# A change to a kernel

A Trainium2 kernel in raw Bass. Each change is traced through the code before it is run; then its result is given, and at the end why.

## The inputs

The reference program's inputs, by name, type and shape:

~~~text
r_strength: float32 [512, 4, 4]
r_x: float32 [512, 256]
L0_rec_er_W1: float32 [256, 256]
L0_rec_er_b1: float32 [256]
L0_rec_er_g1: float32 [256]
L0_rec_er_be1: float32 [256]
L0_rec_er_W2: float32 [2048, 256]
L0_rec_er_b2: float32 [2048]
L0_rec_ei_W1: float32 [256, 256]
L0_rec_ei_b1: float32 [256]
L0_rec_ei_g1: float32 [256]
L0_rec_ei_be1: float32 [256]
L0_rec_ei_W2: float32 [2048, 256]
L0_rec_ei_b2: float32 [2048]
L0_rec_Wq_r: float32 [512, 512]
L0_rec_bq_r: float32 [512]
L0_rec_Wq_i: float32 [512, 512]
L0_rec_bq_i: float32 [512]
L0_rec_Wk_r: float32 [512, 512]
L0_rec_bk_r: float32 [512]
L0_rec_Wk_i: float32 [512, 512]
L0_rec_bk_i: float32 [512]
L0_rec_Wv_r: float32 [512, 512]
L0_rec_bv_r: float32 [512]
L0_rec_Wv_i: float32 [512, 512]
L0_rec_bv_i: float32 [512]
L0_rec_Wo_r: float32 [512, 512]
L0_rec_bo_r: float32 [512]
L0_rec_Wo_i: float32 [512, 512]
L0_rec_bo_i: float32 [512]
L0_rec_int_Wr: float32 [4, 512, 512]
L0_rec_int_Wi: float32 [4, 512, 512]
L0_rec_meas_Mr: float32 [512, 512]
L0_rec_meas_Mi: float32 [512, 512]
L0_rec_post_W: float32 [512, 512]
L0_rec_post_b: float32 [512]
L0_rec_post_g: float32 [512]
L0_rec_post_be: float32 [512]
~~~

## The kernel

This version passes the check below. Parts that the changes do not touch are left out, as marked.

~~~python
from contextlib import ExitStack
import concourse.bass as bass
from concourse import mybir
ALU = mybir.AluOpType
ACT = mybir.ActivationFunctionType
AX = mybir.AxisListType
F32 = mybir.dt.float32
F32R = mybir.dt.float32r
BF16 = mybir.dt.bfloat16
P = 128
B, IN, HID, D, N, OUT, H = 512, 256, 256, 512, 4, 512, 8
HALVES = 2
HB = B // HALVES
BT = B // P
KH = HID // P
KD = D // P
C = H // 2
G = HB // 32
BANKS = 8
SLOTS = 3
SLOT = 2048
SOFTMAX_AT = 2
SPLITS = 4
DW = 3
AHEAD = 2
TINY = 1e-37
EPS = 1e-5
SCALE = (D // H) ** -0.5
def timeline():
    steps = [("enc",), ("encT",)]
    for h in range(HALVES):
        steps += [("nodes", h, 0)]
        steps += [("nodes", h, 1)]
        if h:
            steps += [("cosines", h - 1, KD - 1)]
        steps += [("k", h, 0)]
        if h:
            steps += [("super", h - 1, KD - 1)]
        steps += [("q", h, 0)]
        if h:
            steps += [("square", h - 1), ("norm", h - 1), ("rnorm", h - 1)]
        steps += [("k", h, 1), ("q", h, 1)]
        steps += [("score", h, 0), ("k", h, 2), ("q", h, 2), ("score", h, 1), ("k", h, 3), ("q", h, 3), ("score", h, 2)]
        steps += [("value", h, 0, 0), ("score", h, 3)]
        steps += [("value", h, 0, g) for g in range(1, G)]
        steps += [("value", h, 1, g) for g in range(SOFTMAX_AT)]
        steps += [("softmax", h)]
        steps += [("value", h, 1, g) for g in range(SOFTMAX_AT, G)]
        steps += [("mix", h, gp) for gp in range(G // 2)]
        steps += [("attn_out", h, 0), ("attn_out", h, 1)]
        for et in range(KD):
            steps += [("inter", h, et, 0)]
            if et:
                steps += [("cosines", h, et - 1)]
            steps += [("inter", h, et, 1)]
            if et:
                steps += [("super", h, et - 1)]
    return steps + [("cosines", 1, KD - 1), ("meas", 0), ("super", 1, KD - 1), ("amp", 0), ("square", 1), ("meas", 1),
                    ("norm", 1), ("amp", 1), ("rnorm", 1), ("post", 0), ("post", 1)]
def tiles_of(step):
    s, a = step[0], step[1:]
    if s == "enc":
        return [(("enc", b), "enc_sum", 1) for b in range(BT)]
    if s == "encT":
        return [(("encT", b), "h_ready", 4) for b in range(BT)]
    if s == "nodes":
        return [(("nodes", *a, n, dp), "s_lo_ready", 2) for n in range(N) for dp in range(2)]
    if s in ("k", "q"):
        k = 2 if s == "k" else 4
        return [(("qk", *a, np_, s + p), sem, k) for np_ in range(2) for p, sem in (("r", "qk_by_act"), ("i", "qk_by_dve"))]
    if s == "score":
        return [(("score", *a, g), "sq_ready", 1) for g in range(G)]
    if s == "value":
        return [(("value", *a), "vi_ready" if a[1] else "vr_ready", 1)]
    if s == "mix":
        return [(("mix", *a, c), "mix_by_dve" if c % 2 else "mix_by_act", 4) for c in range(C)]
    if s == "attn_out":
        return [(("attn_out", *a, et, ri), "ai_ready" if ri else "ar_ready", 1) for et in range(KD) for ri in range(2)]
    if s == "inter":
        return [(("inter", *a, 0), "rr_ready", 1), (("inter", *a, 1), "rr_ready", 1), (("inter", *a, 2), "i_ready", 1)]
    if s == "norm":
        return [(("norm", *a), "norm_read", 1)]
    if s == "meas":
        out = []
        for op in range(2):
            out += [(("meas", *a, op, 0), "mrr_ready", 1), (("meas", *a, op, 1), "mrr_ready", 1), (("meas", *a, op, 2), "mi_ready", 1)]
        return out
    if s == "post":
        return [(("post", *a, bt), "post_sum", 1) for bt in range(HB // P)]
    return []
def loads_of(step):
    s, a = step[0], step[1:]
    if s == "nodes":
        return [("W2", a[1], 0), ("W2", a[1], 1)]
    if s == "k":
        return [("Wqk", a[1])]
    if s == "value" and a[2] == 0:
        return [("Wv", a[1])]
    if s == "attn_out" and a[1] == 0:
        return [("Wo", 0), ("Wo", 1)]
    if s == "inter":
        return [("Wint", a[1], a[2])]
    if s == "meas" and a[0] == 0:
        return [("M", 0), ("M", 1)]
    if s == "post" and a[0] == 0:
        return [("Wp",)]
    return []
def build(nc, out, xT, w1, w2r, w2i, wqk, wvr, wvi, wor, woi, wint, mr, mi, wp, cols, rows, ident, mask, strength):
    steps = timeline()
    number, emptied, counts = {}, {}, {}
    last_tile = {}
    for st in steps:
        for key, sem, k in tiles_of(st):
            number[key] = len(number)
            counts[sem] = counts.get(sem, 0) + k
            emptied[number[key]] = (sem, counts[sem])
            last_tile[st] = number[key]
    loads, load_at = [], {}
    for st in steps:
        for ld in loads_of(st):
            key = (st, ld)
            load_at[key] = len(loads)
            loads.append([st, ld])
    last_use = []
    for st, ld in loads:
        if ld[0] == "Wo":
            last_use.append(("attn_out", st[1], 1))
        else:
            last_use.append(st)
    splits, split_at = [], {}
    for st, ld in loads:
        if st[0] in ("k", "value"):
            for j in range(2):
                split_at[(st, j)] = len(splits)
                if st[0] == "k":
                    last = number[("qk", st[1], st[2], 1, "qi" if j else "ki")]
                else:
                    last = number[("value", st[1], st[2], G - 1)]
                splits.append((st, ld, j, last))
    splits_half = len(splits) // HALVES
    assert splits_half % SPLITS == 0
    units, unit_at = [], {}
    for st in steps:
        if st[0] == "inter" or st == ("meas", 0):
            for op in range(2 if st[0] == "meas" else 1):
                unit_at[(st, op)] = len(units)
                tile = ("meas", 1, op, 2) if st[0] == "meas" else (*st, 2)
                units.append((st, op, number[tile]))
    with ExitStack() as ctx:
        def sb(name, shape, dt=F32):
            return ctx.enter_context(nc.sbuf_tensor(name, shape, dt))
        ps = [ctx.enter_context(nc.psum_tensor(f"bank{i}", [P, 512], F32)) for i in range(BANKS)]
        sems = {}
        def sem(name):
            if name not in sems:
                sems[name] = ctx.enter_context(nc.semaphore(name))
            return sems[name]
        ring = sb("ring", [P, SLOTS, SLOT])
        regions = (("X", [P, 12288]),
                   ("Y", [P, 8192]),
                   ("T", [P, 72 * 256]),
                   ("dw", [P, DW, 1024]))
        with ExitStack() as first:
            X, Y, T, dw = (first.enter_context(nc.sbuf_tensor(n, shape, F32)) for n, shape in regions)
        Xs, Ys, Ts, dws = (sb(n + "_split", shape, F32R) for n, shape in regions)
        hT = sb("hT", [P, 2, KH, B])
        sq = sb("sq", [P, 2, 512])
        diag = sb("diag", [P, G, 32])
        col = sb("col", [P, cols.shape[1]])
        ncol = sb("ncol", [P, C])
        idn = sb("idn", [P, P])
        msk = sb("msk", [P, 32])
        ones = sb("ones", [P, 2])
        small = sb("small", [P, 40])
        rnorm = sb("rnorm", [P, 2 * HALVES])
        ssum0 = sb("ssum0", [P, KD, HB])
        Q = T[:, 0:8192].rearrange("p (u h v q) -> p u h v q", u=2, h=2, v=2)
        K = [T[:, x * 256:x * 256 + 2048].rearrange("p (h q) -> p h q", h=2) for x in (44, 32)]
        A = X[:].rearrange("p (r k n b) -> p r k n b", r=3, k=KD, n=N)
        S = [z[:, 0:8192].rearrange("p (e k q) -> p e k q", e=2, k=KD) for z in (Ys, Xs)]
        S_node = [z[:, 0:8192].rearrange("p (e k g n b) -> p e k n g b", e=2, k=KD, g=G, n=N) for z in (Ys, Xs)]
        split_ring = [z.rearrange("p (s f) -> p s f", s=2) for z in
                      (Xs[:, 8192:10240], Xs[:, 10240:12288], Ts[:, 56 * 256:64 * 256], dws[:, 1:3, :].rearrange("p a f -> p (a f)"))]
        MX = Y[:].rearrange("p (r c q) -> p r c q", r=2, c=C)
        def A_rows(r, k, rh):
            return A[:, r, k, :, rh * P:(rh + 1) * P].rearrange("p n (g b) -> p n g b", g=4)
        def t(kb, size):
            return T[:, kb * 256:kb * 256 + size]
        V = t(0, 8192).rearrange("p (g c f) -> p g c f", g=G, c=C)
        PR = t(32, 4096).rearrange("p (u q b) -> p u q b", u=4, q=32)
        sm = [t(48 + j, 256) for j in range(8)]
        st_bc = t(0, 4096).rearrange("p (s b) -> p s b", s=16)
        yq = [Y[:, j * 2048:(j + 1) * 2048] for j in range(4)]
        RI2 = [[z.rearrange("p (r n b) -> p r n b", r=2, n=N) for z in half]
               for half in ((yq[0], yq[1], yq[2], t(16, 2048)), (yq[0], yq[1], t(16, 2048), yq[0]))]
        zsq2 = [[z.rearrange("p (r q) -> p r q", r=2) for z in half]
                for half in ((yq[3], yq[3], yq[3], t(24, 2048)), (yq[2],) * KD)]
        n2 = t(32, 1024)
        y0 = t(36, 1024)
        y2 = t(40, 1024)
        pr = t(24, 3072).rearrange("p (r k b) -> p r k b", r=2, k=6)
        cc = t(36, 1536).rearrange("p (k b) -> p k b", k=6)
        prod = t(24, 2048).rearrange("p (r n b) -> p r n b", r=2, n=N)
        U = t(44, 2048).rearrange("p (r n b) -> p r n b", r=2, n=N)
        Efl = T[:, 52 * 256:54 * 256].bitcast(BF16).rearrange("p (n b) -> p n b", n=N)
        Eij = T[:, 56 * 256:59 * 256].bitcast(BF16).rearrange("p (k b) -> p k b", k=6)
        Wt, W1, W2 = (t(x, 1024).rearrange("p (n b) -> p n b", n=N) for x in (59, 24, 28))
        SUP2 = [z.rearrange("p (r k b) -> p r k b", r=2, k=KD) for z in (t(64, 2048), yq[3])]
        xs = t(0, 1024).rearrange("p (k b) -> p k b", k=2)
        w1s = t(4, 1024).rearrange("p (e k o) -> p e k o", e=2, k=2)
        b1s = t(8, 512)
        hs = t(10, 2048).rearrange("p (u f) -> p u f", u=BT)
        hn = t(18, 2048).rearrange("p (u f) -> p u f", u=BT)
        stat = t(26, 48).rearrange("p (u e s) -> p u e s", u=BT, e=2)
        aggr = t(27, 16).rearrange("p (u e s) -> p u e s", u=BT, e=2)
        ev = [t(28 + j, 8).rearrange("p (u e) -> p u e", u=BT) for j in range(4)]
        ssq = t(24, 2048).rearrange("p (r q) -> p r q", r=2)
        ssq1 = [z.rearrange("p (k b) -> p k b", k=KD) for z in (sq[:].rearrange("p u f -> p (u f)"), t(36, 1024))]
        MRI2 = [X[:, j * 2048:(j + 1) * 2048].rearrange("p (r o b) -> p r o b", r=2, o=KD) for j in (0, 1)]
        msq2 = [z.rearrange("p (r q) -> p r q", r=2) for z in (X[:, 4096:6144], t(24, 2048))]
        m22 = [X[:, 6144:7168], t(40, 1024)]
        my2 = [X[:, 7168:8192], t(44, 1024)]
        amp2 = [X[:, 8192:9216], X[:, 9216:10240]]
        ssum2 = [ssum0[:], X[:, 11264:12288].rearrange("p (k b) -> p k b", k=KD)]
        prow = t(16, 1536).rearrange("p (j f) -> p j f", j=3)
        pos = t(0, 2048).rearrange("p (u f) -> p u f", u=BT)
        pon = t(8, 2048).rearrange("p (u f) -> p u f", u=BT)
        bcol = {}
        at = 0
        for name, k in (("b2r", 16), ("b2i", 16), ("bqr", 4), ("bqi", 4), ("bkr", 4), ("bki", 4), ("bvr", 4),
                        ("bvi", 4), ("bor", 4), ("boi", 4), ("gr", 2), ("ber", 2), ("gi", 2), ("bei", 2)):
            bcol[name] = at
            at += k
        def bias(name, j, lo=0, hi=P):
            return col[lo:hi, bcol[name] + j:bcol[name] + j + 1]
        def slot(st, ld):
            return ring[:, load_at[(st, ld)] % SLOTS, :]
        def unit(*key):
            return dw[:, place(unit_at[key]), :]
        def place(n):
            return turn(n) % DW
        def turn(n):
            st = units[n][0]
            return n - unit_at[(("inter", st[1] if st[0] == "inter" else HALVES - 1, 0, 0), 0)]
        def split(st, j):
            return split_ring[split_at[(st, j)] % SPLITS]
        def split_free(eng, n):
            h = n // splits_half
            if n % splits_half >= SPLITS:
                eng.wait_ge(sem("tile_full"), splits[n - SPLITS][3] + 1)
            elif h:
                full(eng, ("inter", h - 1, KD - 1, 1, 2))
                if n % SPLITS == 2:
                    superposed(eng, KD * h)
        def split_source(n):
            st, ld, j, _ = splits[n]
            return slot(st, ld)[:, j * 1024:(j + 1) * 1024]
        def split_before(st):
            s, a = st[0], st[1:]
            base = a[0] * splits_half if len(a) else 0
            if s == "nodes" and a[1] == 1:
                return base + 2
            if s == "q":
                return base + 2 * (a[1] + 2)
            if s == "value" and a[1] == 0 and a[2] in (0, 1):
                return base + splits_half
            return 0
        def bank(key):
            return ps[number[key] % BANKS][:, :]
        def full(eng, key):
            eng.wait_ge(sem("tile_full"), number[key] + 1)
        def read_of(eng, key):
            s, n = emptied[number[key]]
            eng.wait_ge(sem(s), n)
        NV, NA, NP, NR = 18, 3, 7, 3
        sup_index = lambda h, et: h * KD + et
        def superposed(eng, tiles):
            eng.wait_ge(sem("sup_v"), NV * tiles)
            eng.wait_ge(sem("sup_p"), NP * tiles)
            eng.wait_ge(sem("sup_r"), NR * tiles)
        def unit_vectors_used(eng, q):
            eng.wait_ge(sem("sup_v"), NV * q + 10)
            eng.wait_ge(sem("sup_p"), NP * q + 1)
        def weighted(eng, dst, k, up):
            o = (0, 3, 5)[k - 1]
            s_ij = st_bc[:, k:k + 5 * (3 - k) + 1:5, :] if up else st_bc[:, 4 * k:4 * k + 5 * (3 - k) + 1:5, :]
            return eng.tensor_tensor(dst[:, k:N] if up else dst[:, 0:N - k], cc[:, o:o + N - k, :], s_ij, ALU.mult)
        def weighted_sum(eng, h, et, r, name, before):
            z = prod[:, r]
            eng.tensor_tensor(z, RI2[h][et][:, r], Wt[:], ALU.mult).then_inc(sem(name), 1)
            eng.wait_ge(sem(name), before + 1)
            eng.tensor_tensor(z[:, 0:2], z[:, 0:2], z[:, 2:4], ALU.add).then_inc(sem(name), 1)
            eng.wait_ge(sem(name), before + 2)
            eng.tensor_tensor(SUP2[h][:, r, et], z[:, 0], z[:, 1], ALU.add).then_inc(sem(name), 1)
        def m_parts(eng, h, op):
            rr = sq[:, op, :].rearrange("p (o b) -> p o b", o=2)
            R, I = (MRI2[h][:, r, 2 * op:2 * op + 2, :] for r in range(2))
            read_of(eng, ("meas", h, op, 1))
            eng.tensor_tensor(I, rr, R, ALU.add).then_inc(sem("m_sum_ready"), 1)
            eng.wait_ge(sem("m_sum_ready"), 2 * h + op + 1)
            eng.tensor_tensor(R, rr, R, ALU.subtract).then_inc(sem("mr_ready"), 1)
        def ssum(eng, h, et):
            ks = slice(0, KD) if et is None else slice(et, et + 1)
            s2 = ssum2[h]
            if h:
                full(eng, ("inter", h, KD - 1, 1, 2))
                superposed(eng, sup_index(h, et) + 1)
            eng.tensor_tensor(s2[:, ks], SUP2[h][:, 0, ks], SUP2[h][:, 1, ks], ALU.add).then_inc(sem("ssum_ready"), 1)
        block = ctx.enter_context(nc.Block())
        @block.sync
        def _(sp):
            sp.dma_start(w1s, w1).then_inc(sem("in_enc"), 16)
            sp.dma_start(b1s, rows[0:1, 0:512].to_broadcast([P, 512])).then_inc(sem("in_b1"), 16)
            sp.dma_start(col[:], cols).then_inc(sem("in_const"), 16)
            sp.dma_start(idn[:], ident).then_inc(sem("in_const"), 16)
            sp.dma_start(msk[:], mask).then_inc(sem("in_const"), 16)
            src = {"W2": lambda e, np_: (w2r, w2i)[e][:, np_, :], "Wqk": lambda c: wqk[:, c, :],
                   "Wv": lambda r: (wvr, wvi)[r], "Wo": lambda r: (wor, woi)[r],
                   "Wint": lambda et, np_: wint[:, et, np_, :], "M": lambda r: (mr, mi)[r], "Wp": lambda: wp}
            for n, (st, ld) in enumerate(loads):
                if n >= SLOTS:
                    if last_use[n - SLOTS][0] in ("k", "value"):
                        sp.wait_ge(sem("w_lo_ready"), split_at[(last_use[n - SLOTS], 1)] + 1)
                    elif loads[n - SLOTS][1][0] == "W2":
                        _, h, e = loads[n - SLOTS][0]
                        full(sp, ("nodes", h, e, 2 * loads[n - SLOTS][1][2] + 1, 1))
                    else:
                        sp.wait_ge(sem("tile_full"), last_tile[last_use[n - SLOTS]] + 1)
                    if last_use[n - SLOTS][0] == "inter":
                        sp.wait_ge(sem("dw_ready"), max(v for k, v in unit_at.items() if k[0] == last_use[n - SLOTS]) + 1)
                sp.dma_start(ring[:, n % SLOTS, :], src[ld[0]](*ld[1:])).then_inc(sem(f"slot{n % SLOTS}"), 16)
        @block.tensor
        def _(pe):
            seen = set()
            def begin(key):
                n = number[key]
                if n >= BANKS:
                    s, k = emptied[n - BANKS]
                    pe.wait_ge(sem(s), k)
            def products(dst, lhs, rhs, start, stop):
                for n, (x, y) in enumerate(((0, 0), (0, 1), (1, 0))):
                    mm = pe.matmul(dst, lhs[x], rhs[y], start=start and n == 0, stop=stop and n == 2)
                return mm
            def norm(h):
                key = ("norm", h)
                begin(key)
                pe.wait_ge(sem("supsq_ready"), h + 1)
                for bt in range(2):
                    for k in range(KD):
                        mm = pe.matmul(bank(key)[:, 2 * bt:2 * bt + 2], ssq1[h][:, k, bt * P:(bt + 1) * P], ones[:, 0:2],
                                       start=k == 0, stop=k == KD - 1)
                mm.then_inc(sem("tile_full"), 1)
            def measure(h, op, q, ks, w):
                if q == 2 and h == 0:
                    pe.wait_ge(sem("dw_ready"), unit_at[(("meas", 0), op)] + 1)
                for k in ks:
                    for o in range(2):
# ... lines 358 to 362 left out
                        mm = pe.matmul(bank(("meas", h, op, q))[:, o * HB:(o + 1) * HB], lhs, rhs,
                                       start=k == 0 and o == 0, stop=k == KD - 1 and o == 1)
                if KD - 1 in ks:
                    mm.then_inc(sem("tile_full"), 1)
            def weights(st, ld):
                n = load_at[(st, ld)]
                if n not in seen:
                    seen.add(n)
                    pe.wait_ge(sem(f"slot{n % SLOTS}"), 16 * (n // SLOTS + 1))
                return slot(st, ld)
            for st in steps:
                s, a = st[0], st[1:]
                if s == "enc":
# ... lines 376 to 383 left out
                        mm.then_inc(sem("tile_full"), 1)
# ... lines 385 to 392 left out
                        mm.then_inc(sem("tile_full"), 1)
# ... lines 394 to 406 left out
                            mm.then_inc(sem("tile_full"), 1)
# ... lines 408 to 421 left out
                                mm.then_inc(sem("tile_full"), 1)
# ... lines 423 to 432 left out
                        mm.then_inc(sem("tile_full"), 1)
                if s == "value":
# ... lines 435 to 437 left out
                    for k in range(KD):
                        first = ("value", h, e, 0)
                        if g == 0 and k % 2 == 0:
                            pe.wait_ge(sem("w_lo_ready"), split_at[(first, k // 2)] + 1)
                        w = split(first, k // 2).rearrange("p s (k f) -> p s k f", k=2)
                        mm = products(bank(key), [S[x][:, e, k, g * P:(g + 1) * P] for x in range(2)],
                                      [w[:, x, k % 2, :] for x in range(2)], k == 0, k == KD - 1)
                    mm.then_inc(sem("tile_full"), 1)
# ... lines 446 to 460 left out
                        mm.then_inc(sem("tile_full"), 1)
# ... lines 462 to 474 left out
                            mm.then_inc(sem("tile_full"), 1)
                if s == "inter":
# ... lines 477 to 481 left out
                    for q in range(3):
# ... lines 483 to 493 left out
                        mm.then_inc(sem("tile_full"), 1)
                if s == "norm":
                    norm(*a)
                if s == "meas":
                    (h,) = a
# ... lines 499 to 524 left out
                        mm.then_inc(sem("tile_full"), 1)
        @block.scalar
        def _(act):
# ... lines 528 to 530 left out
            for st in steps:
                s, a = st[0], st[1:]
                while split_done < split_before(st):
# ... lines 534 to 536 left out
                    act.wait_ge(sem(f"slot{k % SLOTS}"), 16 * (k // SLOTS + 1))
                    act.activation(split_ring[n % SPLITS][:, 0], split_source(n), ACT.Copy).then_inc(sem("w_hi_ready"), 1)
                    split_done += 1
                if s == "enc":
# ... lines 541 to 562 left out
                if s == "k":
                    h, c = a
                    if h and c == 0:
                        unit_vectors_used(act, sup_index(h - 1, KD - 1))
                    u = c % 2
# ... lines 568 to 574 left out
                if s == "q":
                    h, c = a
                    if h == 0 and c == 0:
                        act.wait_ge(sem("ncol_ready"), 1)
                    if h and c < 2:
                        superposed(act, KD * h)
                        if c:
                            act.wait_ge(sem("supsq_ready"), h)
                    u = c % 2
                    for np_ in range(2):
# ... lines 585 to 592 left out
                if s == "score":
                    h, c = a
                    if h and c == 0:
                        act.wait_ge(sem("r_ready"), 2 * KD * h)
                        read_of(act, ("norm", h - 1))
                    for g in range(G):
                        i = (h * C + c) * G + g
# ... lines 600 to 602 left out
                        act.activation(sq[:, i % 2, :], bank(("score", h, c, g)), ACT.Square).then_inc(sem("sq_ready"), 1)
                if s == "value" and a[1] == 0:
                    h, e, g = a
                    key = ("value", h, 0, g)
# ... lines 607 to 633 left out
                if s == "inter":
                    h, et, np_ = a
                    i = 2 * sup_index(h, et) + np_
                    for q in range(2):
# ... lines 638 to 644 left out
                        else:
                            if np_ == 0 and sup_index(h, et) >= 3:
                                superposed(act, sup_index(h, et) - 2)
                            dst = RI2[h][et][:, 0, 2 * np_:2 * np_ + 2, :]
                        act.activation(dst, bank(("inter", h, et, np_, q)).rearrange("p (n b) -> p n b", n=2), ACT.Copy).then_inc(sem("rr_ready"), 1)
                if s == "cosines":
                    h, et = a
                    q = sup_index(h, et)
                    RI = RI2[h][et]
# ... lines 654 to 664 left out
                    act.activation(y2, y0, ACT.Square).then_inc(sem("sup_a"), 1)
                if s == "square":
                    (h,) = a
                    superposed(act, KD * (h + 1))
                    act.activation(ssq[:], SUP2[h].rearrange("p r k b -> p r (k b)"), ACT.Square).then_inc(sem("norm_a"), 1)
                if s == "rnorm":
                    (h,) = a
                    act.wait_ge(sem("norm_v"), 4 * h + 1)
                    act.activation(small[:, 12:14], small[:, 10:12], ACT.Abs_reciprocal_sqrt).then_inc(sem("norm_a"), 1)
                if s == "meas":
                    (h,) = a
                    for op in range(2):
                        for q in range(2):
                            key = ("meas", h, op, q)
                            full(act, key)
                            if q == 0 and h == 0:
                                act.wait_ge(sem("r_ready"), 2 * KD * HALVES)
                            if q == 0 and h == 1:
                                act.wait_ge(sem("mr_ready"), op + 1)
                            dst = sq[:, op, :].rearrange("p (o b) -> p o b", o=2) if q == 0 else MRI2[h][:, 0, 2 * op:2 * op + 2, :]
# ... lines 685 to 687 left out
                    if h:
                        act.wait_ge(sem("supsq_ready"), h + 1)
                    act.activation(msq2[h], MRI2[h].rearrange("p r o b -> p r (o b)"), ACT.Square).then_inc(sem("amp_a"), 1)
                if s == "amp":
# ... lines 692 to 697 left out
                    act.activation(small[:, 20 + 2 * h:22 + 2 * h], small[:, 16 + 2 * h:18 + 2 * h], ACT.Abs_reciprocal_sqrt).then_inc(sem("post_a"), 1)
                    for bt in range(2):
                        i = 2 * h + bt
                        if bt:
                            act.wait_ge(sem("post_v"), h + 1)
                        else:
                            act.wait_ge(sem("post_p"), 2 * h + 2)
                        act.activation(pos[:, i, :], pon[:, i, :], ACT.Gelu).then_inc(sem("post_a"), 1)
                        act.wait_ge(sem("post_a"), 3 * h + bt + 2)
                        act.dma_start(out[i * P:(i + 1) * P, :], pos[:, i, :]).then_inc(sem("outs"), 16)
            act.wait_ge(sem("outs"), 16 * BT)
        @block.vector
        def _(dve):
            done = {}
            def mark(ins, name):
                done[name] = done.get(name, 0) + 1
                ins.then_inc(sem(name), 1)
                return done[name]
            def step(ins, name):
                dve.wait_ge(sem(name), mark(ins, name))
            def refine(y, x, y_, name, tmp):
                step(dve.tensor_tensor(tmp, y_, y_, ALU.mult), name)
                step(dve.scalar_tensor_tensor(tmp, tmp, -0.5, x, ALU.mult, ALU.mult), name)
                return dve.scalar_tensor_tensor(y, tmp, 1.5, y_, ALU.add, ALU.mult)
            def rnorms(h):
                full(dve, ("norm", h))
                dve.tensor_copy(small[:, 34:36], bank(("norm", h))[:, 0:4:2]).then_inc(sem("norm_read"), 1)
                dve.wait_ge(sem("norm_read"), h + 1)
                step(dve.tensor_scalar(small[:, 10:12], small[:, 34:36], 1e-8, None, ALU.add), "norm_v")
                dve.wait_ge(sem("norm_a"), 2 * h + 2)
                step(refine(rnorm[:, 2 * h:2 * h + 2], small[:, 10:12], small[:, 12:14], "norm_v", small[:, 34:36]), "norm_v")
            dve.memset(ones[:], 1.0).then_inc(sem("ones_ready"), 1)
            dve.wait_ge(sem("in_b1"), 16)
            dve.wait_ge(sem("in_const"), 48)
            dve.tensor_scalar(ncol[:], col[:, bcol["bqr"]:bcol["bqr"] + 4], -1.0, None, ALU.mult).then_inc(sem("ncol_ready"), 1)
            for st in steps:
                s, a = st[0], st[1:]
                if s == "enc":
                    for b in range(BT):
                        full(dve, ("enc", b))
                        dve.tensor_tensor(hs[:, b, :], bank(("enc", b)), b1s, ALU.add).then_inc(sem("enc_sum"), 1)
                        dve.wait_ge(sem("enc_sum"), b + 1)
                        for e in range(2):
                            mark(dve.bn_stats(stat[:, b, e, :], hs[:, b, e * HID:(e + 1) * HID]), "enc_v")
                    dve.wait_ge(sem("enc_v"), done["enc_v"])
                    for b in range(BT):
                        for e in range(2):
                            mark(dve.bn_aggr(aggr[:, b, e, :], stat[:, b, e, :]), "enc_v")
                    dve.wait_ge(sem("enc_v"), done["enc_v"])
                    dve.tensor_scalar(ev[0][:], aggr[:, :, :, 1], EPS, None, ALU.add).then_inc(sem("var_ready"), 1)
                    dve.wait_ge(sem("var_ready"), 1)
                    dve.wait_ge(sem("rstd0_ready"), 1)
                    step(refine(ev[2][:], ev[0][:], ev[1][:], "enc_v", ev[3][:]), "enc_v")
                    for b in range(BT):
                        for e in range(2):
                            dve.tensor_scalar(hn[:, b, e * HID:(e + 1) * HID], hs[:, b, e * HID:(e + 1) * HID],
                                              aggr[:, b, e, 0:1], ev[2][:, b, e:e + 1], ALU.subtract, ALU.mult
                                              ).then_inc(sem("hn_ready"), 1)
                if s == "nodes":
                    h, e = a
                    if h and e == 0:
                        full(dve, ("inter", h - 1, KD - 1, 1, 2))
                    for n in range(N):
                        for dp in range(2):
                            key = ("nodes", h, e, n, dp)
                            done["s_lo"] = done.get("s_lo", 0) + 2
                            dve.wait_ge(sem("s_hi_ready"), done["s_lo"])
                            for d in range(2):
                                dve.scalar_tensor_tensor(S_node[1][:, e, 2 * dp + d, n], bank(key)[:, d * HB:(d + 1) * HB].rearrange("p (g b) -> p g b", g=G),
                                                         bias("b2i" if e else "b2r", 4 * n + 2 * dp + d), S_node[0][:, e, 2 * dp + d, n],
                                                         ALU.add, ALU.subtract).then_inc(sem("s_lo_ready"), 1)
                if s == "k":
                    h, c = a
                    if h and c == 0:
                        unit_vectors_used(dve, sup_index(h - 1, KD - 1))
                    u = c % 2
                    for np_ in range(2):
                        nn = slice(np_ * 512, (np_ + 1) * 512)
                        key = ("qk", h, c, np_, "ki")
                        full(dve, key)
                        src = bank(key)
                        dve.tensor_scalar(K[u][0:64, 1, nn], src[0:64], bias("bki", c, 0, 64), None, ALU.add).then_inc(sem("qk_by_dve"), 1)
                        dve.tensor_scalar(K[u][64:128, 0, nn], src[64:128], bias("bki", c, 64, 128), None, ALU.add).then_inc(sem("qk_by_dve"), 1)
                if s == "q":
                    h, c = a
                    if h and c == 0:
                        superposed(dve, KD * h)
                    u = c % 2
                    for np_ in range(2):
                        nn = slice(np_ * 512, (np_ + 1) * 512)
                        key = ("qk", h, c, np_, "qi")
                        full(dve, key)
                        src = bank(key)
                        lo, hi = (src[0:64], bias("bqi", c, 0, 64)), (src[64:128], bias("bqi", c, 64, 128))
                        for dst, (x, bb) in ((Q[0:64, u, 1, 0, nn], lo), (Q[64:128, u, 1, 1, nn], lo),
                                             (Q[64:128, u, 0, 0, nn], hi), (Q[0:64, u, 0, 1, nn], hi)):
                            dve.tensor_scalar(dst, x, bb, None, ALU.add).then_inc(sem("qk_by_dve"), 1)
                if s == "score":
                    h, c = a
                    for g in range(G):
                        i = (h * C + c) * G + g
                        dve.wait_ge(sem("masked"), 2 * i + 2)
                        if c == 0 and g == 0 and h:
                            dve.wait_ge(sem("smx_in"), 16 * h)
                        dve.tensor_reduce(diag[:, g, c * 8:(c + 1) * 8], sq[:, i % 2, :].rearrange("p (x v n b) -> p x v n b", x=2, v=2, n=N)[:, :, 0],
                                          AX.X, ALU.add).then_inc(sem("diag_ready"), 1)
                if s == "value" and a[1] == 1:
                    h, e, g = a
                    key = ("value", h, 1, g)
                    full(dve, key)
                    dst = V[:, g].rearrange("p c (u f) -> p c u f", u=4)[:, :, 1:3, :]
                    src = bank(key).rearrange("p (c u f) -> p c u f", c=C, u=2)
                    dve.tensor_copy(dst, src).then_inc(sem("vi_ready"), 1)
                if s == "softmax":
                    (h,) = a
                    X0 = sm[6].rearrange("p (g m q) -> p g m q", g=2, m=4)
                    dve.wait_ge(sem("diag_ready"), (h + 1) * C * G)
                    for m in range(4):
                        for gq in range(4):
                            mark(dve.tensor_copy(X0[32 * gq:32 * gq + 32, :, m, :], diag[32 * m:32 * m + 32, gq:G:4, :]), "smx_in")
                    dve.wait_ge(sem("smx_in"), 16 * (h + 1))
                    step(dve.tensor_scalar(sm[0], sm[6], 1e-8, None, ALU.add), "smx_v")
                    dve.wait_ge(sem("smx_a"), 2 * h + 1)
                    step(refine(sm[3], sm[0], sm[1], "smx_w", sm[2]), "smx_w")
                    step(dve.tensor_tensor(sm[7], sm[0], sm[3], ALU.mult), "smx_v")
                    q4 = lambda z: z.rearrange("p (g m q) -> p g q m", g=2, m=4)
                    mx = sm[2][:, 0:64].rearrange("p (g q) -> p g q", g=2)
                    step(dve.tensor_reduce(mx, q4(sm[7]), AX.X, ALU.max), "smx_v")
                    bc = lambda z: z.unsqueeze(2).to_broadcast([P, 2, 4, 32])
                    v4 = lambda z: z.rearrange("p (g m q) -> p g m q", g=2, m=4)
                    mark(dve.tensor_tensor(v4(sm[4]), v4(sm[7]), bc(mx), ALU.subtract), "smx_v")
                    mark(dve.tensor_copy(small[:, 39:40], ones[:, 0:1]), "smx_v")
                    dve.wait_ge(sem("smx_v"), 6 * h + 5)
                    dve.wait_ge(sem("smx_a"), 2 * h + 2)
                    sums = sm[0][:, 0:64].rearrange("p (g q) -> p g q", g=2)
                    step(dve.tensor_reduce(sums, q4(sm[5]), AX.X, ALU.add), "smx_w")
                    rs = sm[1][:, 0:64].rearrange("p (g q) -> p g q", g=2)
                    step(dve.reciprocal(rs, sums), "smx_w")
                    mark(dve.tensor_tensor(v4(sm[3]), v4(sm[5]), bc(rs), ALU.mult), "smx_v")
                    dve.wait_ge(sem("smx_v"), 6 * h + 6)
                    wk = sm[6].rearrange("p (g q) -> p g q", g=G)
                    for m in range(4):
                        for gq in range(4):
                            mark(dve.tensor_copy(wk[32 * m:32 * m + 32, gq:G:4, :], v4(sm[3])[32 * gq:32 * gq + 32, :, m, :]), "smx_out")
                    dve.wait_ge(sem("smx_out"), 16 * (h + 1))
                if s == "mix":
                    h, gp = a
                    def spread(g):
                        wk = sm[6].rearrange("p (g q) -> p g q", g=G)
                        if g >= 4:
                            full(dve, ("mix", h, g // 2 - 2, C - 1))
                        dve.tensor_tensor(PR[:, g % 4], wk[:, g].unsqueeze(2).to_broadcast([P, 32, 32]),
                                          msk[:].unsqueeze(1).to_broadcast([P, 32, 32]), ALU.mult).then_inc(sem("prob_by_dve"), 1)
                    if gp == 0:
                        spread(1)
                        spread(3)
                    for c in range(1, C, 2):
                        key = ("mix", h, gp, c)
                        full(dve, key)
                        for x, lo, r in ((0, 0, 0), (0, 64, 1), (1, 0, 1), (1, 64, 0)):
                            src = bank(key)[lo:lo + 64, x * 256:(x + 1) * 256]
                            dst = MX[lo:lo + 64, r, c, gp * 256:(gp + 1) * 256]
                            dve.tensor_scalar(dst, src, bias("bvi" if r else "bvr", c, lo, lo + 64), None, ALU.add).then_inc(sem("mix_by_dve"), 1)
                    if 2 * gp + 5 < G:
                        spread(2 * gp + 5)
                if s == "attn_out":
                    h, np_ = a
                    for et in range(KD):
                        key = ("attn_out", h, np_, et, 1)
                        full(dve, key)
                        dve.tensor_scalar(A_rows(1, et, np_), bank(key).rearrange("p (g n b) -> p n g b", g=4, n=N),
                                          bias("boi", et), None, ALU.add).then_inc(sem("ai_ready"), 1)
                if s == "inter":
                    h, et, np_ = a
                    i = 2 * sup_index(h, et) + np_
                    dve.wait_ge(sem("rr_ready"), 2 * i + 2)
                    if np_ == 0 and sup_index(h, et) >= 3:
                        superposed(dve, sup_index(h, et) - 2)
                    R, I = (RI2[h][et][:, r, 2 * np_:2 * np_ + 2, :] for r in range(2))
# ... lines 877 to 880 left out
                if s == "cosines":
                    h, et = a
                    q = sup_index(h, et)
                    RI = RI2[h][et]
# ... lines 885 to 909 left out
                if s == "super":
                    h, et = a
                    q = sup_index(h, et)
                    RI = RI2[h][et]
# ... lines 914 to 927 left out
                    if et == KD - 1:
                        weighted_sum(dve, h, et, 0, "sup_r", NR * q)
                        if h:
                            dve.wait_ge(sem("amp_a"), 1)
                            dve.scalar_tensor_tensor(m22[0], msq2[0][:, 0], TINY, msq2[0][:, 1], ALU.max, ALU.add).then_inc(sem("amp0"), 1)
                            ssum(dve, h, et)
                if s == "square":
                    (h,) = a
                    if h == 0:
                        superposed(dve, KD)
                        ssum(dve, h, None)
                    dve.wait_ge(sem("norm_a"), 2 * h + 1)
                    dve.tensor_tensor(ssq1[h][:].rearrange("p k b -> p (k b)"), ssq[:, 0], ssq[:, 1], ALU.add).then_inc(sem("supsq_ready"), 1)
                if s == "rnorm":
                    rnorms(*a)
                if s == "meas":
                    (h,) = a
                    for op in range(2):
# ... lines 946 to 950 left out
                        I = MRI2[h][:, 1, 2 * op:2 * op + 2, :]
                        dve.tensor_tensor(I, bank(("meas", h, op, 2)).rearrange("p (o b) -> p o b", o=2), I, ALU.subtract).then_inc(sem("mi_ready"), 1)
                if s == "amp" and a[0] == 1:
                    m2, my, amp, msq = m22[1], my2[1], amp2[1], msq2[1]
                    dve.wait_ge(sem("amp_a"), 3)
# ... lines 956 to 960 left out
                if s == "post":
                    (h,) = a
                    dve.wait_ge(sem("in_post"), 16)
                    for bt in range(2):
                        i = 2 * h + bt
                        key = ("post", h, bt)
                        full(dve, key)
                        dve.scalar_tensor_tensor(pos[:, i, :], bank(key), rnorm[:, i:i + 1], prow[:, 0], ALU.mult, ALU.add).then_inc(sem("post_sum"), 1)
                        dve.wait_ge(sem("post_sum"), i + 1)
                        step(dve.bn_stats(small[:, 28:34], pos[:, i, :]), "post_s")
# ... lines 971 to 982 left out
        def _(pool):
# ... lines 984 to 988 left out
                    pool.wait_ge(sem("tile_full"), units[n - DW][2] + 1)
                else:
                    pool.wait_ge(sem("tile_full"), splits[splits_half * (st[1] + 1) - 1][3] + 1)
# ... lines 992 to 1003 left out
            def derive_upto(n):
                while derived[0] <= n:
                    derive(derived[0])
                    derived[0] += 1
            split_done = 0
            for st in steps:
                s, a = st[0], st[1:]
                while split_done < split_before(st):
                    n = split_done
                    pool.wait_ge(sem("w_hi_ready"), n + 1)
                    pool.tensor_tensor(split_ring[n % SPLITS][:, 1], split_source(n), split_ring[n % SPLITS][:, 0], ALU.subtract).then_inc(sem("w_lo_ready"), 1)
                    split_done += 1
                if s == "score":
# ... lines 1017 to 1027 left out
                    def spread(g):
                        wk = sm[6].rearrange("p (g q) -> p g q", g=G)
                        if g >= 4:
                            full(pool, ("mix", h, g // 2 - 2, C - 1))
                        pool.wait_ge(sem("smx_out"), 16 * (h + 1))
                        pool.tensor_tensor(PR[:, g % 4], wk[:, g].unsqueeze(2).to_broadcast([P, 32, 32]),
                                           msk[:].unsqueeze(1).to_broadcast([P, 32, 32]), ALU.mult).then_inc(sem("prob_by_pool"), 1)
# ... lines 1035 to 1052 left out
                if s == "inter":
                    h, et, np_ = a
                    if (et, np_) == (KD - 1, 1) and h == HALVES - 1:
                        derive_upto(len(units) - 1)
                    derive_upto(min(unit_at[(st, 0)] + AHEAD, unit_at[(("inter", h, KD - 1, 1), 0)]))
                    i = 2 * sup_index(h, et) + np_
                    R = RI2[h][et][:, 0, 2 * np_:2 * np_ + 2, :]
# ... lines 1060 to 1068 left out
                if s == "super":
# ... lines 1070 to 1080 left out
                    weighted_sum(pool, h, et, 1, "sup_p", NP * q + 4)
                if s == "amp" and a[0] == 0:
                    superposed(pool, HALVES * KD)
                    pool.dma_start(prow[:], rows[0:1, 512:2048].rearrange("o (j f) -> o j f", j=3).to_broadcast([P, 3, 512])).then_inc(sem("in_post"), 16)
# ... lines 1085 to 1093 left out
                    pool.tensor_tensor(amp, my, m2, ALU.mult).then_inc(sem("amp0"), 1)
                if s == "meas" and a[0] == 0:
                    for et in range(KD - 1):
                        ssum(pool, 1, et)
# ... lines 1098 to 1107 left out
def kernel(r_strength, r_x, **w):
# ... lines 1109 to 1112 left out
    def tiles(m):
        k, n = m.shape
        return m.reshape(k // P, P, n).transpose(1, 0, 2)
    def turned(v):
        return v.reshape(*v.shape[:-1], -1, 2, 64)[..., ::-1, :].reshape(v.shape)
    def columns(v):
        return v.reshape(-1, P).T
    def w2(m):
        m = m.T.reshape(KH, P, 2, 2, D)
        return m.transpose(1, 2, 0, 3, 4).reshape(P, 2, -1)
# ... lines 1123 to 1134 left out
    arrays = {
# ... lines 1136 to 1143 left out
        "mask": np.tile(np.eye(32, dtype=np.float32), (4, 1)),
# ... lines 1145 to 1148 left out
    for name, arr in arrays.items():
        sent[f"in_{name}"] = np.ascontiguousarray(arr)
        args[name] = nc.dram_tensor(f"in_{name}", arr.shape, mybir.dt.from_np(arr.dtype), kind="ExternalInput").ap()
    out = nc.dram_tensor("out", (B, OUT), F32, kind="ExternalOutput").ap()
# ... lines 1153 to 1156 left out
~~~

## The check

Each version is built for the chip and then run in the instruction-level simulator with its race detector on. The run must end, and the outputs must be finite and agree with the reference within bounds. A version can fail by a data race, a semaphore race, a deadlock, NaN or inf, wrong values, a read of memory that it has not written, or a refusal by the build. The simulator fills memory that was never written with NaN and refuses most reads of bytes that still belong to an earlier tile.

## Change 1, to the kernel above

~~~diff
--- before.py
+++ after.py
@@ -38,8 +38,10 @@
             steps += [("super", h - 1, KD - 1)]
         steps += [("q", h, 0)]
         if h:
-            steps += [("square", h - 1), ("norm", h - 1), ("rnorm", h - 1)]
+            steps += [("square", h - 1)]
         steps += [("k", h, 1), ("q", h, 1)]
+        if h:
+            steps += [("norm", h - 1), ("rnorm", h - 1)]
         steps += [("score", h, 0), ("k", h, 2), ("q", h, 2), ("score", h, 1), ("k", h, 3), ("q", h, 3), ("score", h, 2)]
         steps += [("value", h, 0, 0), ("score", h, 3)]
         steps += [("value", h, 0, g) for g in range(1, G)]
@@ -180,7 +182,7 @@
         S = [z[:, 0:8192].rearrange("p (e k q) -> p e k q", e=2, k=KD) for z in (Ys, Xs)]
         S_node = [z[:, 0:8192].rearrange("p (e k g n b) -> p e k n g b", e=2, k=KD, g=G, n=N) for z in (Ys, Xs)]
         split_ring = [z.rearrange("p (s f) -> p s f", s=2) for z in
-                      (Xs[:, 8192:10240], Xs[:, 10240:12288], Ts[:, 56 * 256:64 * 256], dws[:, 1:3, :].rearrange("p a f -> p (a f)"))]
+                      (Xs[:, 8192:10240], Xs[:, 10240:12288], dws[:, 1:3, :].rearrange("p a f -> p (a f)"), Ts[:, 56 * 256:64 * 256])]
         MX = Y[:].rearrange("p (r c q) -> p r c q", r=2, c=C)
         def A_rows(r, k, rh):
             return A[:, r, k, :, rh * P:(rh + 1) * P].rearrange("p n (g b) -> p n g b", g=4)
@@ -250,7 +252,7 @@
                 eng.wait_ge(sem("tile_full"), splits[n - SPLITS][3] + 1)
             elif h:
                 full(eng, ("inter", h - 1, KD - 1, 1, 2))
-                if n % SPLITS == 2:
+                if n % SPLITS == 3:
                     superposed(eng, KD * h)
         def split_source(n):
             st, ld, j, _ = splits[n]
@@ -260,6 +262,8 @@
             base = a[0] * splits_half if len(a) else 0
             if s == "nodes" and a[1] == 1:
                 return base + 2
+            if s == "k" and a[1] == 0:
+                return base + 3
             if s == "q":
                 return base + 2 * (a[1] + 2)
             if s == "value" and a[1] == 0 and a[2] in (0, 1):
~~~

### Trace

1. The hunks in order:
   - `timeline`: for h=1, ("norm",0) and ("rnorm",0) move from behind ("square",0) to behind ("q",1,1). Tile numbers, banks, and the life of `sq` (which is `ssq1[0]`) and `ssq` are touched.
   - `split_ring`: entry 2 becomes `dw[:,1:3]` and entry 3 becomes T KB 56..64.
   - `split_free`: the `superposed` wait moves from n%4==2 to n%4==3.
   - `split_before`: a `k` step with c=0 returns base+3, so split base+2 is issued earlier.

2. Tile numbering. `number` and `emptied` are rebuilt from `steps`, and the printed engine loops walk the same list. Norm's tile now follows k(1,1) and q(1,1), 4 tiles each. Its `begin` therefore waits for the first tile of k(1,1), emptied by ACT in that step, before ACT's rnorm. Eight tiles later, score(1,0,7) takes norm's bank and waits `norm_read` 1. The DVE copy of bank("norm") gives it. The bank shift closes on `begin`.

3. Does the moved norm form a cycle? PE norm waits `supsq_ready` 1, from DVE's square(0), which waits `norm_a` 1 from ACT's square(0). Both precede k(1,1). DVE's rnorm then waits `norm_a` 2, and ACT gives that after `norm_v` 1, the first step of `rnorms`. ACT's q(1,1) waits `supsq_ready` 1, still given earlier. No cycle. `norm_a` still counts square, rnorm, square, rnorm, and `norm_v` grows by 4 per half.

4. Could `sq` be overwritten before PE reads it for the later norm? The next writer is ACT in score(1,0), behind `read_of(act, ("norm", h - 1))`, that is `norm_read` 1. DVE gives that after `full` on norm, and norm is still before score. Closed.

5. Did the old rnorm position protect K[1], Q or `ssq` by accident? K[1] is T 32..40, over `n2`, `y0` and `cc`. ACT and DVE both run `superposed(…, KD * h)` in q(1,0), before k(1,1). Q with u=1 is T 16..32, and `ssq` is 24..32. ACT's write at q(1,1) waits `supsq_ready` 1, incremented by the DVE instruction that reads `ssq`. DVE's own Q writes come behind that read on its queue, which the Trainium skill's PSUM page calls strict FIFO. That read had itself waited for ACT's write through `norm_a` 1. `small[:,10:14]` and 34:36 have no printed user between the two positions; softmax uses column 39. Closed.

6. Split numbers. Each half has 8 splits from k and 4 from value, 12 in all. Before nodes(h,1): base+0, base+1. Before k(h,0): base+2. Before q(h,0): base+3. Then 4,5 before q1; 6,7 before q2; 8,9 before q3; 10,11 at value. Since 12%4==0, n=14 has place 2 and n=15 place 3.

7. Is `dw[1:3]` free for n=14 before k(1,0)? Its earlier users are pool's derived units and PE's third inter tile. `full(eng, ("inter", h - 1, KD - 1, 1, 2))` waits for the last such PE read in half 0. `derive_upto` at printed inter steps is capped by the half's last unit. For n=2 nothing wrote `dw` before.

8. Is T 56..64 free for n=15? It holds `Eij` (56..59) and `Wt` (59..63), used by cosines and super of (0,3). n=15 is issued at q(1,0), after super, with n%4==3, so `superposed(eng, 4)` waits 72, 28 and 12. In half 0, the encoder's buffers end below KB 32, so n=3 finds it unused.

9. Late reuse. Slot 2's last split is now n=10 and slot 3's is n=11; both carry last tile value(h,1,7). Pool's derive branch waits `splits[splits_half * (st[1] + 1) - 1][3] + 1`, that same tile, so the swap loses nothing there. Derive's condition is partly left out. T 56..64 is next written by cosines, after inter tiles which PE issues behind value.

10. Does the earlier split deadlock? For n=14 ACT needs load 25 (20..23 are nodes, 24 is k(1,0)). SP frees its slot by load 22 and `full` on nodes(1,1,1,1), whose tiles ACT and DVE empty before k. In half 0 it is load 5, freed by nodes(0,1,1,1). Pool waits `w_hi_ready` 15 ahead of super(0,3); ACT issues split 14 before its `unit_vectors_used` and without `superposed`. With the old ring, T 56..64 at that point would have needed super and closed a loop; the swap removes it. Pool then reaches super, which frees n=15.

11. Operands: both regions are 2048 F32R words per partition, viewed as 2×1024, as before. No new engine touches them, and PE looks up value weights through `split`.

12. The riskiest access is n=14 into `dw[:,1:3]`, closed by the `full` on inter(0,3,1,2). The late norm's read of `sq` is closed by `norm_read`. No fault stands in the printed lines; a pass is expected, with the left-out part of derive as the remaining doubt.

Verdict before the run: it passes the check (chance of passing: 90 in 100).

### Result

The version failed with a data race.

~~~text
RaceCondition: Single-core race (core 0)
WRITE(T) without proper synchronization with prior op READ(T) which is DVE instruction #378, but this WRITE is only synchronized with DVE instructions through #372.
Prior Instruction I-4430 : DVE TensorTensor wait:S[norm_a]>=1 out=[dt.float32@sq_set:[[1024, 128], [1, 1024]]] in=[dt.float32@T_set+6144:[[18432, 128], [1, 1024]], dt.float32@T_set+7168:[[18432, 128], [1, 1024]]] op=AluOpType.add  update:S[supsq_ready]++1
Current Instruction I-4438 : DVE TensorScalarPtr wait:S[tile_full]>=190 out=[dt.float32@T_set+6144:[[18432, 64], [1, 512]]] in=[dt.float32@bank5_set:[[512, 64], [1, 512]], dt.float32@col_set+37:[[72, 64], [1, 1]]] op0=AluOpType.add reverse0=False op1=AluOpType.bypass reverse1=False apply_transpose=False is_tensor_scalar_addr=False is_scalar_tensor_tensor=False is_tensor_tensor_scan=False negate_second_output=False  update:S[qk_by_dve]++1
~~~

## Trying a fix

The prior operation, I-4430, is DVE's add in `square` for h=0: it reads `ssq`, T words 6144 to 8191, and increments `supsq_ready`. The current one, I-4438, is DVE's first Q write in q(1,1), `Q[0:64, u, 1, 0, nn]` with u=1: 4096+2048=6144. It waits only for `tile_full`. Trace step 5 takes queue order for completion, but the detector wants a semaphore. Formerly `rnorms(0)` stood between: its `full` on norm followed PE's `supsq_ready` wait. Moving ("norm",0) and ("rnorm",0) behind q(1,1) removed that cover. The repair must order DVE's u=1 writes after the add; a wait in DVE's q step, beside the existing ACT one, keeps the late norm. DVE's K[1] writes at KB 32..40 miss `ssq`; no like slip shows elsewhere.

~~~diff
--- before.py
+++ after.py
@@ -787,4 +787,6 @@
                     if h and c == 0:
                         superposed(dve, KD * h)
+                    if h and c == 1:
+                        dve.wait_ge(sem("supsq_ready"), h)
                     u = c % 2
                     for np_ in range(2):
~~~

At h=1, c=1 DVE waits for `supsq_ready` 1, which its own earlier add supplies, so all four u=1 destinations in both `np_` passes follow the read. No cycle arises: that add needs only ACT's square. The next increment, in square(1), comes after this wait on DVE, so the count stays safe. Bytes and counts are unchanged. What remains is a fault behind this one, in the left-out derive condition or at the moved norm. Chance of passing: 90 in 100.

The patched version passed the check.

The run confirms that the race is gone and that no second fault lay behind it under this check; the patched version was not run on a chip. The patch cures the reported race and keeps the late norm and the new split order. It gives up only DVE's freedom to start these writes before its add is complete. A wait for `supsq_ready` at `h + 1` directly behind the add in `square` would also serve. "That add needs only ACT's square" is too narrow: `superposed(dve, KD)` stands before it on DVE. DVE has already waited for the same counts in q(1,0), so there is still no cycle.

## Why change 1 failed

The deciding rule comes from the message: order on one DVE queue does not synchronise, so a write over bytes that an earlier instruction reads needs a wait that covers that read, or an explicit drain between the two. The Trainium skill's VectorE page measures stale same-engine reads after writes; here a write follows a read, so harm on a chip is unclear, not run. Four DVE instructions of k(1,1) also stand between the two, and in those measurements one intervening DVE instruction removed the staleness.

The trace in hindsight. Step 5 went wrong. It found the right pair, `ssq` at 24..32 under Q with u=1, then closed it with "DVE's own Q writes come behind that read on its queue". Strict FIFO orders issue and is no wait for the earlier instruction's completion; the Trainium skill's VectorE page warns that the engine's DRAIN is no data-visibility fence. The `norm_a` wait cited next orders ACT's write before the read, and says nothing of the read's end.

Printed code showed the gap: ACT's q branch has `if h and c < 2:` and waits `supsq_ready` at c=1, while DVE's has only `if h and c == 0:`. The kernel also puts waits between dependent DVE instructions through `step`. Listing the waits inside the moved `rnorms` would have shown `full(dve, ("norm", h))` leaving the space between read and write.

The bank count in step 2 and the load count in step 10 hold on recount: norm is tile 192, score(1,0,7) is tile 200, and split n=14 uses load 25. Step 12's "No fault stands in the printed lines" falls with step 5.

To carry over. When a block with waits is moved later past an access, check whether those waits ordered that access after an earlier one to the same bytes, where either of the two writes; this holds on one engine as well. For this checker, in-order issue on the VectorE queue does not replace a semaphore wait.
